# FP8 tokens and FP8 transpose ahead of the FFN, high-priority ordered convolution matmuls, and an earlier pipeline timetable

A Trainium2 kernel in Tile, reviewed for correctness before it was run.

## The reference

~~~python
import numpy as np
import jax
import jax.numpy as jnp
def _softmax(x, axis=-1):
    return jax.nn.softmax(x, axis=axis)
def _gelu(x):
    return jax.nn.gelu(x, approximate=True)
def _silu(x):
    return jax.nn.silu(x)
def _sigmoid(x):
    return jax.nn.sigmoid(x)
def _layernorm(x, axis=-1, eps=1e-5):
    m = jnp.mean(x, axis=axis, keepdims=True)
    v = jnp.var(x, axis=axis, keepdims=True)
    return (x - m) / jnp.sqrt(v + eps)
def _scatter_add(tgt, idx, src, axis=0):
    return tgt.at[idx].add(src)
def _segment_sum(src, seg, n):
    return jax.ops.segment_sum(src, seg, n)
kernel_name = 'mk_conv_attn_hybrid_d2_conv_nhwc96_61e016'
def setup_inputs(seed: int = 0):
    np.random.seed(seed)
    _w = jnp.asarray
    def _rec_inputs():
        import jax
        import jax.numpy as jnp
        _gk = jax.random.key(seed)
        x = 7.572e-06 + 1 * jax.random.normal(jax.random.fold_in(_gk, 1), (32, 56, 56, 96), jnp.float32)
        return x
    x = _rec_inputs()
    def _L0_conv_setup():
        import jax, jax.numpy as jnp
        import numpy as np
        D_MODEL = 96
        RATIO = 2
        D_INNER = D_MODEL * RATIO
        D_CONV = 3
        LN_EPS = 1e-05
        key = jax.random.key(seed)
        k = jax.random.split(key, 6)
        B, H, W = (32, 56, 56)
        x = jax.random.normal(k[0], (B, H, W, D_MODEL), dtype=jnp.float32)
        ln_w = jnp.ones((D_MODEL,), jnp.float32)
        ln_b = jnp.zeros((D_MODEL,), jnp.float32)
        w_in = jax.random.normal(k[1], (D_MODEL, 2 * D_INNER), jnp.float32) * (1.0 / np.sqrt(D_MODEL))
        b_in = jnp.zeros((2 * D_INNER,), jnp.float32)
        conv_w = jax.random.normal(k[2], (D_CONV, D_CONV, D_INNER, D_MODEL), jnp.float32) * (1.0 / np.sqrt(D_CONV * D_CONV * D_INNER))
        conv_b = jnp.zeros((D_MODEL,), jnp.float32)
        return {'x': x, 'ln_w': ln_w, 'ln_b': ln_b, 'w_in': w_in, 'b_in': b_in, 'conv_w': conv_w, 'conv_b': conv_b}
    _L0_conv_all = _L0_conv_setup()
    _L0_conv_in = {k: v for k, v in _L0_conv_all.items() if k in ('ln_w', 'ln_b', 'w_in', 'b_in', 'conv_w', 'conv_b', )}
    del _L0_conv_all
    def _L1_attn_setup():
        import jax, jax.numpy as jnp
        import numpy as np
        B, N, C, H = (32, 4096, 96, 192)
        EPS = 1e-05
        def _bn(v, gamma, beta, mean, var):
            return (v - mean) * (gamma / jnp.sqrt(var + EPS)) + beta
        key = jax.random.key(seed)
        ks = jax.random.split(key, 8)
        s = 0.05
        return {'x': jax.random.normal(ks[0], (B, N, C), dtype=jnp.float32), 'w1': jax.random.normal(ks[1], (H, C), dtype=jnp.float32) * s, 'bn1_gamma': jnp.ones((H,), jnp.float32), 'bn1_beta': jnp.zeros((H,), jnp.float32), 'bn1_mean': jnp.zeros((H,), jnp.float32), 'bn1_var': jnp.ones((H,), jnp.float32), 'r': jax.random.normal(ks[2], (H, H), dtype=jnp.float32) * s, 'i': jax.random.normal(ks[3], (H, H), dtype=jnp.float32) * s, 'rb': jax.random.normal(ks[4], (H,), dtype=jnp.float32) * s, 'ib': jax.random.normal(ks[5], (H,), dtype=jnp.float32) * s, 'w2': jax.random.normal(ks[6], (C, H), dtype=jnp.float32) * s, 'bn2_gamma': jnp.ones((C,), jnp.float32), 'bn2_beta': jnp.zeros((C,), jnp.float32), 'bn2_mean': jnp.zeros((C,), jnp.float32), 'bn2_var': jnp.ones((C,), jnp.float32)}
    _L1_attn_all = _L1_attn_setup()
    _L1_attn_in = {k: v for k, v in _L1_attn_all.items() if k in ('w1', 'bn1_gamma', 'bn1_beta', 'bn1_mean', 'bn1_var', 'r', 'i', 'rb', 'ib', 'w2', 'bn2_gamma', 'bn2_beta', 'bn2_mean', 'bn2_var', )}
    del _L1_attn_all
    def _L1_ffn_setup():
        import jax, jax.numpy as jnp
        import numpy as np
        def _float_quantize(x, exp_bits, man_bits):
            bias = 2 ** (exp_bits - 1) - 1
            _, e = jnp.frexp(x)
            e = e - 1
            e = jnp.maximum(e, 1 - bias)
            scale = jnp.exp2((e - man_bits).astype(x.dtype))
            q = jnp.round(x / scale) * scale
            max_val = jnp.asarray((2.0 - 2.0 ** (-man_bits)) * 2.0 ** bias, x.dtype)
            q = jnp.where(jnp.abs(q) > max_val, jnp.sign(q) * jnp.inf, q)
            return jnp.where(x == 0, jnp.zeros_like(x), q)
        EXP_MUL, MAN_MUL = (5, 2)
        EXP_ACC, MAN_ACC = (5, 10)
        q_mul = lambda x: _float_quantize(x, EXP_MUL, MAN_MUL)
        q_acc = lambda x: _float_quantize(x, EXP_ACC, MAN_ACC)
        def _qlinear(x, W, b):
            y = q_acc(jnp.einsum('bsk,nk->bsn', q_mul(x), q_mul(W)))
            return q_acc(y + q_mul(b))
        key = jax.random.key(seed)
        ks = jax.random.split(key, 5)
        n_embd, hidden = (96, 4 * 96)
        B, S = (16, 4096)
        s_in = 1.0 / np.sqrt(n_embd)
        s_h = 1.0 / np.sqrt(hidden)
        return {'x': jax.random.normal(ks[0], (B, S, n_embd), jnp.float32), 'W1': jax.random.normal(ks[1], (hidden, n_embd), jnp.float32) * s_in, 'b1': jax.random.normal(ks[2], (hidden,), jnp.float32) * s_in, 'W2': jax.random.normal(ks[3], (n_embd, hidden), jnp.float32) * s_h, 'b2': jax.random.normal(ks[4], (n_embd,), jnp.float32) * s_h}
    _L1_ffn_all = _L1_ffn_setup()
    _L1_ffn_in = {k: v for k, v in _L1_ffn_all.items() if k in ('W1', 'b1', 'W2', 'b2', )}
    del _L1_ffn_all
    return {
        "x": x,
        "L0_conv_ln_w": _L0_conv_in["ln_w"],
        "L0_conv_ln_b": _L0_conv_in["ln_b"],
        "L0_conv_w_in": _L0_conv_in["w_in"],
        "L0_conv_b_in": _L0_conv_in["b_in"],
        "L0_conv_conv_w": _L0_conv_in["conv_w"],
        "L0_conv_conv_b": _L0_conv_in["conv_b"],
        "L1_attn_w1": _L1_attn_in["w1"],
        "L1_attn_bn1_gamma": _L1_attn_in["bn1_gamma"],
        "L1_attn_bn1_beta": _L1_attn_in["bn1_beta"],
        "L1_attn_bn1_mean": _L1_attn_in["bn1_mean"],
        "L1_attn_bn1_var": _L1_attn_in["bn1_var"],
        "L1_attn_r": _L1_attn_in["r"],
        "L1_attn_i": _L1_attn_in["i"],
        "L1_attn_rb": _L1_attn_in["rb"],
        "L1_attn_ib": _L1_attn_in["ib"],
        "L1_attn_w2": _L1_attn_in["w2"],
        "L1_attn_bn2_gamma": _L1_attn_in["bn2_gamma"],
        "L1_attn_bn2_beta": _L1_attn_in["bn2_beta"],
        "L1_attn_bn2_mean": _L1_attn_in["bn2_mean"],
        "L1_attn_bn2_var": _L1_attn_in["bn2_var"],
        "L1_ffn_W1": _L1_ffn_in["W1"],
        "L1_ffn_b1": _L1_ffn_in["b1"],
        "L1_ffn_W2": _L1_ffn_in["W2"],
        "L1_ffn_b2": _L1_ffn_in["b2"],
    }
def reference(x, L0_conv_ln_w, L0_conv_ln_b, L0_conv_w_in, L0_conv_b_in, L0_conv_conv_w, L0_conv_conv_b, L1_attn_w1, L1_attn_bn1_gamma, L1_attn_bn1_beta, L1_attn_bn1_mean, L1_attn_bn1_var, L1_attn_r, L1_attn_i, L1_attn_rb, L1_attn_ib, L1_attn_w2, L1_attn_bn2_gamma, L1_attn_bn2_beta, L1_attn_bn2_mean, L1_attn_bn2_var, L1_ffn_W1, L1_ffn_b1, L1_ffn_W2, L1_ffn_b2):
    import jax
    import jax.numpy as jnp
    def _L0_conv_ref(x, ln_w, ln_b, w_in, b_in, conv_w, conv_b):
        import jax, jax.numpy as jnp
        import numpy as np
        D_MODEL = 96
        RATIO = 2
        D_INNER = D_MODEL * RATIO
        D_CONV = 3
        LN_EPS = 1e-05
        mu = jnp.mean(x, axis=-1, keepdims=True)
        var = jnp.mean(jnp.square(x - mu), axis=-1, keepdims=True)
        h = (x - mu) * jax.lax.rsqrt(var + LN_EPS) * ln_w + ln_b
        xz = jnp.einsum('bhwc,cd->bhwd', h, w_in) + b_in
        x1, z = jnp.split(xz, 2, axis=-1)
        y = jax.lax.conv_general_dilated(x1, conv_w, window_strides=(1, 1), padding='SAME', dimension_numbers=('NHWC', 'HWIO', 'NHWC')) + conv_b
        return x + jax.nn.silu(y)
    def _L1_attn_ref(x, w1, bn1_gamma, bn1_beta, bn1_mean, bn1_var, r, i, rb, ib, w2, bn2_gamma, bn2_beta, bn2_mean, bn2_var):
        import jax, jax.numpy as jnp
        import numpy as np
        B, N, C, H = (32, 4096, 96, 192)
        EPS = 1e-05
        def _bn(v, gamma, beta, mean, var):
            return (v - mean) * (gamma / jnp.sqrt(var + EPS)) + beta
        h = jnp.einsum('bnc,hc->bnh', x, w1)
        h = jax.nn.relu(_bn(h, bn1_gamma, bn1_beta, bn1_mean, bn1_var))
        X = jnp.fft.fft(h, axis=1, norm='ortho')
        rd = jnp.diagonal(r)
        idg = jnp.diagonal(i)
        xr = jax.nn.relu(X.real * rd - X.imag * idg + rb)
        xi = jax.nn.relu(X.imag * rd + X.real * idg + ib)
        y = jnp.fft.ifft(xr + 1j * xi, axis=1, norm='ortho').real.astype(jnp.float32)
        o = jnp.einsum('bnh,ch->bnc', y, w2)
        return _bn(o, bn2_gamma, bn2_beta, bn2_mean, bn2_var)
    def _L1_ffn_ref(x, W1, b1, W2, b2):
        import jax, jax.numpy as jnp
        import numpy as np
        def _float_quantize(x, exp_bits, man_bits):
            bias = 2 ** (exp_bits - 1) - 1
            _, e = jnp.frexp(x)
            e = e - 1
            e = jnp.maximum(e, 1 - bias)
            scale = jnp.exp2((e - man_bits).astype(x.dtype))
            q = jnp.round(x / scale) * scale
            max_val = jnp.asarray((2.0 - 2.0 ** (-man_bits)) * 2.0 ** bias, x.dtype)
            q = jnp.where(jnp.abs(q) > max_val, jnp.sign(q) * jnp.inf, q)
            return jnp.where(x == 0, jnp.zeros_like(x), q)
        EXP_MUL, MAN_MUL = (5, 2)
        EXP_ACC, MAN_ACC = (5, 10)
        q_mul = lambda x: _float_quantize(x, EXP_MUL, MAN_MUL)
        q_acc = lambda x: _float_quantize(x, EXP_ACC, MAN_ACC)
        def _qlinear(x, W, b):
            y = q_acc(jnp.einsum('bsk,nk->bsn', q_mul(x), q_mul(W)))
            return q_acc(y + q_mul(b))
        h = jax.nn.relu(_qlinear(x, W1, b1))
        y = _qlinear(h, W2, b2)
        return y
    def _gn(v, G=32, eps=1e-5):
        B_, H_, W_, C_ = v.shape
        g = v.reshape(B_, H_, W_, G, C_ // G)
        m = jnp.mean(g, axis=(1, 2, 4), keepdims=True)
        s = jnp.var(g, axis=(1, 2, 4), keepdims=True)
        return ((g - m) / jnp.sqrt(s + eps)).reshape(v.shape)
    def _ln_c(v, eps=1e-6):
        m = jnp.mean(v, axis=-1, keepdims=True)
        s = jnp.var(v, axis=-1, keepdims=True)
        return (v - m) / jnp.sqrt(s + eps)
    def _ln_t(v, eps=1e-5):
        m = jnp.mean(v, axis=-1, keepdims=True)
        s = jnp.var(v, axis=-1, keepdims=True)
        return (v - m) / jnp.sqrt(s + eps)
    def _to_tokens(v):
        B_, H_, W_, C_ = v.shape
        return v.reshape(B_, H_ * W_, C_)
    def _from_tokens(t, like):
        return t.reshape(like.shape)
    x = _L0_conv_ref(x, L0_conv_ln_w, L0_conv_ln_b, L0_conv_w_in, L0_conv_b_in, L0_conv_conv_w, L0_conv_conv_b)
    t = _to_tokens(x)
    t = t + _L1_attn_ref(_ln_t(t), L1_attn_w1, L1_attn_bn1_gamma, L1_attn_bn1_beta, L1_attn_bn1_mean, L1_attn_bn1_var, L1_attn_r, L1_attn_i, L1_attn_rb, L1_attn_ib, L1_attn_w2, L1_attn_bn2_gamma, L1_attn_bn2_beta, L1_attn_bn2_mean, L1_attn_bn2_var)
    t = t + _L1_ffn_ref(_ln_t(t), L1_ffn_W1, L1_ffn_b1, L1_ffn_W2, L1_ffn_b2)
    x = _from_tokens(t, x)
    return x
~~~

## The kernel before

This version passed the check below.

~~~python
from contextlib import ExitStack
import numpy as np
import concourse.bass as bass
import concourse.tile as tile
from concourse import mybir
from concourse.masks import make_identity
from concourse._compat import with_exitstack
F32 = mybir.dt.float32
F16 = mybir.dt.float16
F8 = mybir.dt.float8e5
AF = mybir.ActivationFunctionType
ALU = mybir.AluOpType
AX = mybir.AxisListType
C = 96
HW = 56
N = HW * HW
N1, N2 = 112, 28
S = 56
NP = S // 2
PG = 4
NS = NP // PG
UNITS = ((0, 8), (8, 16), (16, 24), (24, 28))
H = 192
FF = 384
WG, WC = HW // 4, 6
PAIRS = ((1, 3), (2, 4), (0, 5))
G4 = 4
NG = N2 // G4
EPS = 1e-5
LN_CHUNKS = ((0, 8), (8, 16), (16, 24), (24, 28))
NT, CT = 4, N2 // 4
CB, NR = 32, 3
HALVES = ((0, 4), (4, NG))
ORDER = [CT * t + g for g in range(NG) for t in range(NT)]
LN_W, LN_B, B_IN, BN1, BN2, NPAR = 0, 1, 2, 4, 12, 16
RD, IDG, RB, IB = range(4)
def width(p):
    return 2 * N2 + (p < UNITS[0][1])
def first(p):
    return 2 * (2 * N2 * p + min(p, UNITS[0][1]))
@with_exitstack
def hybrid_kernel(ctx: ExitStack, tc: tile.TileContext, x, par, spar, cpar, w_in, conv_w, w1, w2, fw1, fb1, fw2, fb2, fa, fb, ib, ia, rows6, out):
    nc = tc.nc
    nb = x.shape[0]
    const = ctx.enter_context(tc.tile_pool(name="const", bufs=1))
    ident = const.tile([128, 128], F32, name="ident")
    make_identity(nc, ident)
    mhalf = const.tile([N1, N2], F32, name="mhalf")
    nc.gpsimd.memset(mhalf, -0.5)
    fa_sb = const.tile([N1, 112], F32, name="fa_sb")
    ia_sb = const.tile([113, N1], F32, name="ia_sb")
    fb_sb = const.tile([112, first(NP)], F32, name="fb_sb")
    ib_sb = const.tile([114, NP, 112], F32, name="ib_sb")
    par_sb = const.tile([C, NPAR], F32, name="par_sb")
    spar_sb = const.tile([128, 2, 4], F32, name="spar_sb")
    cpar_sb = const.tile([128, NR], F32, name="cpar_sb")
    wv = const.tile([C + 1, WC, 3, C], F32, name="wv")
    rows6_sb = const.tile([N1, 2 * WC * WG], F32, name="rows6_sb")
    w1a = const.tile([C + 1, H], F32, name="w1a")
    w2x = const.tile([128, C], F32, name="w2x")
    w2y = const.tile([128, 2, C], F32, name="w2y")
    w1q = const.tile([C, FF], F8, name="w1q")
    w2q = const.tile([128, 3, C], F8, name="w2q")
    b1q = const.tile([128, 3], F32, name="b1q")
    b2q = const.tile([N1, G4, C], F16, name="b2q")
    xas = [const.tile([N1, 8, C + 1], F32, name=f"xa{i}") for i in range(2)]
    img = const.tile([C + 1, 2, N2 + 2, WC, WG], F32, name="img")
    ys = [const.tile([113, G4, C], F32, name=f"y{i}") for i in range(4)]
    scal = const.tile([128, 3, 2], F32, name="scal")
    xnp = ctx.enter_context(tc.tile_pool(name="xnp", bufs=2))
    sums = ctx.enter_context(tc.tile_pool(name="sums", bufs=8))
    stp = ctx.enter_context(tc.tile_pool(name="stp", bufs=3))
    psum = ctx.enter_context(tc.tile_pool(name="psum", bufs=1, space=bass.MemoryType.PSUM))
    psq = ctx.enter_context(tc.tile_pool(name="psq", bufs=2, space=bass.MemoryType.PSUM))
    def stats(t, kind, b, i):
        n = t.shape[1]
        name = f"{kind}_{b}_{i}"
        st = stp.tile([N1, n, 3], F32, tag=f"st{kind}", name=f"st_{name}")
        for j in range(0, n, 2):
            nc.vector.bn_stats(
                st[:, j : j + 2].rearrange("p j s -> p (j s)"), t[:, j : j + 2, :C].rearrange("p j c -> p c j")
            )
        var = stp.tile([N1, n], F32, tag="var", name=f"var_{name}")
        nc.vector.tensor_scalar(var, st[:, :, 2], 1.0 / C, EPS, ALU.mult, ALU.add)
        rs = sums.tile([N1, n], F32, tag=f"rs{kind}", name=f"rs_{name}")
        nc.gpsimd.tensor_tensor(rs, var, mhalf[:, :n], ALU.pow)
        return st[:, :, 1], var, rs
    def to_channels(xs, b, g, kind):
        rows = xs.shape[2]
        ps = psum.tile([rows, G4, N1], F32, tag="tp", name=f"tp_{kind}_{b}_{g}")
        for j in range(G4):
            nc.tensor.transpose(ps[:, j, :], xs[:, j, :], ident[:N1, :N1])
        return ps
    def image(xa, b, g, t0):
        ps = psq.tile([C + 1, 2, 2, WC * WG], F32, tag="q", name=f"im_{b}_{g}_{t0}")
        for j in range(2):
            nc.tensor.matmul(ps[:, j], xa[:, j, :], rows6_sb, start=True, stop=True)
        j0 = CT * t0 + g + 1
        nc.scalar.copy(img[:, :, j0 : j0 + CT + 1 : CT].rearrange("c h j k g -> c j h (k g)"), ps)
    def conv(s, b, r, part):
        ps = s[part] = psq.tile([128, 2, 2, CT, WG], F32, tag="q", name=f"cv_{b}_{r}_{part}")
        for at, k in enumerate(PAIRS[part]):
            for dx in range(3):
                for t in range(NT):
                    cols = img[:, :, CT * t + dx : CT * (t + 1) + dx, k, :]
                    w = wv[:, k, dx, r * CB : (r + 1) * CB]
                    nc.tensor.matmul(ps[t * CB : (t + 1) * CB, at], w, cols, start=(dx == 0), stop=(dx == 2))
        if part == 0:
            m = s["m"] = work.tile([128, 2, 2, CT, WG], F32, tag="m", name=f"m_{b}_{r}")
            nc.scalar.copy(m, s.pop(0))
    def conv_sums(s, b, r):
        m, ps = s.pop("m"), s.pop(1)
        sd = s["sd"] = work.tile([128, 2, 2, 2, CT, WG], F32, tag="sd", name=f"sd_{b}_{r}")
        nc.vector.tensor_tensor(sd[:, 0], m, ps, ALU.add)
        nc.vector.tensor_tensor(sd[:, 1], m, ps, ALU.subtract)
        s["y"] = work.tile([128, CT, WG, 4, 2], F32, tag="s", name=f"s_{b}_{r}")
        conv_row(s, 1, 1, 2.0)
        conv_row(s, 2, 0, 4.0)
    def conv_row(s, row, at, scale):
        y = s["y"][:, :, :, row, :].rearrange("c j g h -> c h j g")
        nc.vector.scalar_tensor_tensor(y, s["sd"][:, at, 1], scale, s["sd"][:, at, 0], ALU.mult, ALU.add)
    def conv_silu(s, r):
        sd = s["sd"]
        nc.vector.tensor_tensor(sd[:, :, 0], s.pop(2), sd[:, :, 0], ALU.add)
        conv_row(s, 0, 0, 1.0)
        conv_row(s, 3, 1, 8.0)
        nc.scalar.activation(s["y"], s["y"], AF.Silu, bias=cpar_sb[:, r : r + 1])
    def to_tokens(s, b, r, half):
        g0, g1 = HALVES[half]
        pt = psq.tile([N1, g1 - g0, 128], F32, tag="q", name=f"st_{b}_{r}_{half}")
        for g in range(g0, g1):
            nc.tensor.transpose(pt[:, g - g0, :], s[:, g].rearrange("c r i h -> c (r i h)"), ident)
        return pt
    def channels(xs, b, g):
        ps = to_channels(xs, b, g, "n2")
        n2t = w3.tile([C + 1, G4, N1], F32, tag="n2t", name=f"n2t_{b}_{g}")
        nc.scalar.copy(n2t, ps)
        return n2t
    def product_a(n2t, rs, b, g, j2):
        ph = psum2.tile([N1, 2, H], F32, tag="c", name=f"ph_{b}_{g}_{j2}")
        for j in range(2):
            nc.tensor.matmul(ph[:, j, :], n2t[:, 2 * j2 + j, :], w1a, start=True, stop=True)
        h = work.tile([N1, 2, H], F32, tag="h", name=f"h_{b}_{g}_{j2}")
        for j in range(2):
            nc.scalar.activation(h[:, j], ph[:, j], AF.Relu, scale=rs[:, 2 * j2 + j : 2 * j2 + j + 1])
        return h
    def transform_a(h, u, b, g, j2):
        pa = psum2.tile([112, 2, H], F32, tag="b", name=f"pa_{b}_{g}_{j2}")
        nc.tensor.matmul(pa, fa_sb, h, start=True, stop=True)
        nc.scalar.copy(u[:, 2 * j2 : 2 * j2 + 2, :], pa)
    def forward(ats, b, m, u):
        p0, p1 = UNITS[m]
        w = width(p0)
        n = PG if u < 2 else (p1 - p0) // 2
        px = psum2.tile([128, n, 2, w], F32, tag="c", name=f"px_{b}_{m}_{u}")
        for j in range(n):
            for half in range(1 if u < 2 else 2):
                p = p0 + u * PG + j if u < 2 else p0 + half * n + j
                rows = slice(0, 128) if u < 2 else slice(64 * half, 64 * half + 64)
                lhs = ats[p // PG][:, p % PG, :128] if u < 2 else ats[p // PG][:, p % PG, 128:]
                nc.tensor.matmul(px[rows, j], lhs, fb_sb[:, first(p) : first(p + 1)], start=True, stop=True)
        i = int(u == 2)
        idg, ibi = spar_sb[:, i, IDG : IDG + 1], spar_sb[:, i, IB : IB + 1]
        re, im = px[:, :, 0, :], px[:, :, 1, :]
        av = work.tile([128, 3, n, w], F32, tag="av", name=f"av_{b}_{m}_{u}")
        nc.scalar.activation(av[:, 0], im, AF.Abs, scale=idg)
        nc.scalar.activation(av[:, 2], re, AF.Identity, scale=idg, bias=ibi)
        nc.scalar.activation(av[:, 1], re, AF.Relu, scale=scal[:, 0, i : i + 1], bias=scal[:, 1, i : i + 1])
        return px, av
    def parts(px, av, b, m, u):
        i = int(u == 2)
        rd, mrd = spar_sb[:, i, RD : RD + 1], scal[:, 2, i : i + 1]
        re, im = px[:, :, 0, :], px[:, :, 1, :]
        sv = work.tile(list(av.shape), F32, tag="sv", name=f"sv_{b}_{m}_{u}")
        nc.vector.scalar_tensor_tensor(sv[:, 0], re, rd, av[:, 0], ALU.mult, ALU.add)
        nc.vector.scalar_tensor_tensor(sv[:, 1], im, mrd, av[:, 2], ALU.mult, ALU.add)
        nc.scalar.activation(sv[:, 1], sv[:, 1], AF.Relu)
        nc.vector.scalar_tensor_tensor(sv[:, 2], im, rd, av[:, 2], ALU.mult, ALU.add)
        return sv
    def relus(sv, av, gt, u):
        i, n = int(u == 2), av.shape[2]
        rb = spar_sb[:, i, RB : RB + 1]
        nc.vector.scalar_tensor_tensor(gt[:, u, :n, 0, :], sv[:, 0], rb, av[:, 1], ALU.add, ALU.max)
        nc.vector.scalar_tensor_tensor(gt[:, u, :n, 1, :], sv[:, 2], 0.0, sv[:, 1], ALU.max, ALU.subtract)
    def four(m, j0):
        p0, p1 = UNITS[m]
        return [[p0 + half * (p1 - p0) // 2 + j0 + j for j in range(2)] for half in range(2)]
    def product_w2(gt, b, m, j0):
        k = 2 * width(UNITS[m][0])
        pg = psum2.tile([k, 2, 2, C], F32, tag="b", name=f"pg_{b}_{m}_{j0}")
        for j in range(2):
            lhs = gt[:, 2, j0 + j].rearrange("c r k -> c (r k)")
            nc.tensor.matmul(pg[:, :, j, :], lhs, w2y, start=True, stop=False, skip_group_check=True)
            for half in range(2):
                p = four(m, j0)[half][j] - UNITS[m][0]
                lhs = gt[:, p // PG, p % PG].rearrange("c r k -> c (r k)")
                nc.tensor.matmul(pg[:, half, j, :], lhs, w2x, start=False, stop=True, skip_group_check=True)
        gw = work.tile([k, 2, 2, C], F32, tag="gw", name=f"gw_{b}_{m}_{j0}")
        nc.scalar.copy(gw.rearrange("k h j c -> k (h j c)"), pg.rearrange("k h j c -> k (h j c)"))
        return gw
    def inverse(gw, b, m, j0):
        pe = psum2.tile([112, 2, 2, C], F32, tag="b", name=f"pe_{b}_{m}_{j0}")
        for half, ps in enumerate(four(m, j0)):
            for j, p in enumerate(ps):
                nc.tensor.matmul(pe[:, half, j, :], ib_sb[: gw.shape[0], p, :], gw[:, half, j, :], start=True, stop=True)
        es = work.tile([112, 2, 2, C], F32, tag="es", name=f"es_{b}_{m}_{j0}")
        nc.scalar.copy(es.rearrange("k h j c -> k (h j c)"), pe.rearrange("k h j c -> k (h j c)"))
        return es
    def transform_out(y, b, g):
        py = psum2.tile([N1, G4, C], F32, tag="c", name=f"py_{b}_{g}")
        nc.tensor.matmul(py, ia_sb, y, start=True, stop=True)
        return py
    def ffn_tokens(xs, b, g):
        ps = to_channels(xs, b, g, "n3")
        n3t = work.tile([C, G4 * N1], F8, tag="n3t", name=f"n3t_{b}_{g}")
        nc.scalar.copy(n3t, ps.rearrange("c j p -> c (j p)"), saturate=False)
        return n3t
    def ffn_in(n3t, b, g, k):
        pf = psum.tile([128, G4 * N1], F32, tag="a", name=f"pf_{b}_{g}_{k}")
        nc.tensor.matmul(pf, w1q[:, k * 128 : (k + 1) * 128], n3t, start=True, stop=True)
        h1 = w3.tile([128, G4 * N1], F16, tag="h1", name=f"h1_{b}_{g}_{k}")
        nc.scalar.copy(h1, pf)
        return h1
    def ffn_relu(h1, hq, b, g, k):
        h2 = w3.tile([128, G4 * N1], F16, tag="h2", name=f"h2_{b}_{g}_{k}")
        if b == nb - 1 and k:
            nc.scalar.activation(h2, h1, AF.Relu, bias=b1q[:, k : k + 1])
        else:
            nc.vector.tensor_scalar(h2, h1, b1q[:, k : k + 1], 0.0, ALU.add, ALU.max)
        nc.vector.tensor_copy(hq[:, k, :], h2, saturate=False)
    def ffn_out(hq, b, g):
        po = psum2.tile([N1, G4, C], F32, tag="b", name=f"po_{b}_{g}")
        for j in range(G4):
            for k in range(3):
                nc.tensor.matmul(
                    po[:, j, :], hq[:, k, j * N1 : (j + 1) * N1], w2q[:, k, :], start=(k == 0), stop=(k == 2)
                )
        y1 = work.tile([N1, G4, C], F16, tag="y1", name=f"y1_{b}_{g}")
        nc.scalar.copy(y1, po)
        return y1
    def ffn_add(y1, tg, b, g):
        y2 = work.tile([N1, G4, C], F16, tag="y2", name=f"y2_{b}_{g}")
        nc.vector.tensor_tensor(y2, y1, b2q, ALU.add)
        nc.vector.tensor_tensor(tg, tg, y2, ALU.add)
    class Image:
        def __init__(self, b):
            self.b = b
            self.tokens = x[b].rearrange("(p j) c -> p j c", j=N2)
            self.result = out[b].rearrange("(p j) c -> p j c", j=N2)
            self.t, self.s, self.n2t, self.hq = {}, {}, {}, {}
            self.u, self.at, self.gt, self.gw, self.held = {}, {}, {}, {}, {}
            self.xa, self.xc, self.rs, self.xl, self.y, self.norm = {}, {}, {}, {}, {}, {}
        def load(self, half):
            n = G4 * (HALVES[half][1] - HALVES[half][0])
            self.t[half] = tpool.tile([N1, n, C + 1], F32, tag=f"t{half}", name=f"t_{self.b}_{half}")
            j0 = G4 * HALVES[half][0]
            nc.sync.dma_start(self.t[half][:, :, :C], self.tokens[:, j0 : j0 + n, :])
        def chunk(self, i):
            j0, j1 = LN_CHUNKS[i]
            return self.t[i // 2][:, i % 2 * 8 : i % 2 * 8 + j1 - j0, :]
        def group(self, g):
            return self.t[g // 4][:, g % 4 * G4 : (g % 4 + 1) * G4, :]
    def ended(g):
        return [g // 2] if g % 2 or g == NG - 1 else []
    def fetch(im, i):
        j0, j1 = LN_CHUNKS[i]
        tag, bufs = ("xn", 2) if im.b == 0 and i == 3 else ("xl", 3)
        im.xl[i] = xnp.tile([N1, j1 - j0, C], F32, tag=tag, bufs=bufs, name=f"xl_{im.b}_{i}")
        nc.sync.dma_start(im.xl[i], im.tokens[:, j0:j1, :])
    def take_in(im, i):
        xl = im.xl.pop(i)
        n = xl.shape[1]
        _, _, rs = stats(xl, "a", im.b, i)
        im.xa[i] = xas[(im.b * len(LN_CHUNKS) + i) % len(xas)]
        nc.vector.tensor_tensor(im.xa[i][:, :n, :C], xl, rs.unsqueeze(2).to_broadcast([N1, n, C]), ALU.mult)
    def make_image(im, i, j):
        g, t0 = divmod(LN_CHUNKS[i][0] + j, NT)
        image(im.xa[i][:, j : j + 2], im.b, g, t0)
    def make_seam(im):
        nc.scalar.copy(img[:, 1, 0], img[:, 0, N2])
        nc.scalar.copy(img[:, 0, N2 + 1], img[:, 1, 1])
    def conv_part(im, r, part):
        if part == 0:
            im.s[r] = {}
        conv(im.s[r], im.b, r, part)
    def conv_first(im, r):
        conv_sums(im.s[r], im.b, r)
    def conv_last(im, r):
        conv_silu(im.s[r], r)
    def conv_tokens(im, r, half):
        im.held["st", r, half] = to_tokens(im.s[r]["y"], im.b, r, half)
    def conv_end(im, r, half):
        t = im.t[half][:, :, r * CB : (r + 1) * CB]
        st = im.held.pop(("st", r, half)).rearrange("p j (t c) -> p (j t) c", c=CB)
        nc.vector.tensor_tensor(t, st, t, ALU.add)
    def norm_b(im, i):
        im.rs[i] = stats(im.chunk(i), "b", im.b, i)
    def deviation(im, i):
        _, var, rs = im.rs[i]
        nc.vector.tensor_tensor(im.chunk(i)[:, :, C], var, rs, ALU.mult)
    def tokens_a(im, g):
        im.n2t[g] = channels(im.group(g), im.b, g)
    def forth(im, g, j2):
        rs = im.rs[g // 2][2][:, g % 2 * G4 : (g % 2 + 1) * G4]
        im.held["h", g, j2] = product_a(im.n2t[g], rs, im.b, g, j2)
    def forth_a(im, g, j2):
        if g + j2 == 0:
            im.da = dram.tile([N2, 112, H], F32, tag="da", name=f"da_{im.b}")
        if j2 == 0:
            im.u[g] = w3.tile([112, G4, H], F32, tag="u", name=f"u_{im.b}_{g}")
        transform_a(im.held.pop(("h", g, j2)), im.u[g], im.b, g, j2)
    def store_a(im, g):
        nc.sync.dma_start(im.da[g * G4 : (g + 1) * G4].rearrange("n m c -> m n c"), im.u.pop(g))
    def fetch_a(im, g):
        if g < NS:
            im.at[g] = w3.tile([112, PG, H], F32, tag="at", name=f"at_{im.b}_{g}")
            rows = im.da.rearrange("n (k p) c -> (n k) p c", p=NP)
            nc.sync.dma_start(im.at[g], rows[:, g * PG : (g + 1) * PG, :])
    def second(im, m, u):
        im.held["px", m, u] = forward(im.at, im.b, m, u)
        if u == 2:
            for g in range(UNITS[m][0] // PG, UNITS[m][1] // PG):
                im.at.pop(g)
    def second_parts(im, m, u):
        px, av = im.held.pop(("px", m, u))
        im.held["sv", m, u] = parts(px, av, im.b, m, u), av
    def second_relus(im, m, u):
        if u == 0:
            w = width(UNITS[m][0])
            im.gt[m] = work.tile([128, 3, PG, 2, w], F32, tag="gt", name=f"gt_{im.b}_{m}")
        relus(*im.held.pop(("sv", m, u)), im.gt[m], u)
    def second_w2(im, m, j0):
        im.gw[m, j0] = product_w2(im.gt[m], im.b, m, j0)
    def second_back(im, m, j0):
        if m + j0 == 0:
            im.de = dram.tile([NP, 112, C], F32, tag="de", name=f"de_{im.b}")
        im.held["es", m, j0] = inverse(im.gw.pop((m, j0)), im.b, m, j0)
    def store_back(im, m, j0):
        p0, p1 = UNITS[m]
        es = im.held.pop(("es", m, j0))
        rows = im.de[p0:p1].rearrange("(h j) m c -> m h j c", h=2)
        for half in range(2):
            nc.sync.dma_start(rows[:, half, j0 : j0 + 2], es[:, half])
    def fetch_y(im, g):
        if g < NG:
            im.y[g] = ys[(im.b * NG + g) % len(ys)]
            rows = im.de.rearrange("p (k n) c -> (p k) n c", n=N2)
            nc.sync.dma_start(im.y[g][:112], rows[:, g * G4 : (g + 1) * G4, :])
    def back(im, g):
        im.held["py", g] = transform_out(im.y.pop(g), im.b, g)
    def back_end(im, g):
        tg = im.group(g)[:, :, :C]
        nc.vector.tensor_tensor(tg, im.held.pop(("py", g)), tg, ALU.add)
        for i in ended(g):
            mu, _, rs = stats(im.chunk(i), "c", im.b, i)
            im.norm[i] = mu, None, rs
    def normal(im, g, j):
        i = g // 2
        if j == 0:
            im.xc[g] = xnp.tile([N1, G4, C], F32, tag="xn", name=f"xn_{im.b}_{g}")
        mu, _, rs = im.norm[i]
        xc = im.xc[g]
        for j in (j, j + 1):
            at = g % 2 * G4 + j
            nc.vector.tensor_scalar(xc[:, j], im.chunk(i)[:, at, :C], mu[:, at : at + 1], rs[:, at : at + 1], ALU.subtract, ALU.mult)
    def ffn_start(im, g):
        im.held["n3", g] = ffn_tokens(im.xc.pop(g), im.b, g)
    def ffn_first(im, g, k):
        im.held["h1", g, k] = ffn_in(im.held["n3", g], im.b, g, k)
    def ffn_middle(im, g, k):
        if k == 0:
            im.hq[g] = w3.tile([128, 3, G4 * N1], F8, tag="hq", name=f"hq_{im.b}_{g}")
        ffn_relu(im.held.pop(("h1", g, k)), im.hq[g], im.b, g, k)
    def ffn_second(im, g):
        im.held["y1", g] = ffn_out(im.hq.pop(g), im.b, g)
    def ffn_end(im, g):
        ffn_add(im.held.pop(("y1", g)), im.group(g)[:, :, :C], im.b, g)
    def store(im, g):
        nc.sync.dma_start(im.result[:, g * G4 : (g + 1) * G4, :], im.group(g)[:, :, :C])
    order = []
    def plan(b):
        im = Image(b)
        def put(when, f, *args):
            order.append((8 * b + when, len(order), lambda: f(im, *args)))
        for i, (j0, j1) in enumerate(LN_CHUNKS):
            at = CONV - 2.45 + 0.7 * i
            put(at - (2.8 if b else 12), fetch, i)
            put(at - 0.55, take_in, i)
            for j in range(0, j1 - j0, 2):
                put(at + 0.08 * j, make_image, i, j)
            put(CONV + 5.7 + 1.5 * i, norm_b, i)
            put(FIRST + 2 * i - 0.6, deviation, i)
        put(CONV - 0.1, make_seam)
        put(CONV, load, 0)
        put(CONV + 1.25, load, 1)
        for r in range(NR):
            at = CONV + 1.85 * r
            for part, when in enumerate((0, 0.5, 1.1)):
                put(at + when, conv_part, r, part)
            put(at + 0.72, conv_first, r)
            put(at + 1.32, conv_last, r)
            for half in range(2):
                put(at + 1.72 + 0.23 * half, conv_tokens, r, half)
                put(at + 1.87 + 0.23 * half, conv_end, r, half)
        for g in range(NG):
            at = FIRST + g
            put(at - 0.35, tokens_a, g)
            for j2 in range(2):
                put(at + 0.15 + 0.6 * j2, forth, g, j2)
                put(at + 0.42 + 0.58 * j2, forth_a, g, j2)
            put(at + 1.2, store_a, g)
            at = BACK + g
            put(max(BACK - 0.6, at - 2.9), fetch_y, g)
            put(at, back, g)
            put(at + 0.15, back_end, g)
            at = FFN + g
            put(at - 0.7, normal, g, 0)
            put(at - 0.55, normal, g, 2)
            put(at - 0.35, ffn_start, g)
            for k in range(3):
                put(at + 0.28 * k, ffn_first, g, k)
                put(at + 0.28 * k + 0.17, ffn_middle, g, k)
            put(at + 1.0, ffn_second, g)
            put(at + 1.15, ffn_end, g)
            put(at + 1.5, store, g)
        for g in range(NS):
            put(max(FIRST + 7.4, g - (1.4 if g % 2 else 2.2)), fetch_a, g)
        for m, (p0, p1) in enumerate(UNITS):
            both = p1 - p0 > PG
            for at, u in ((0, 0), (0.62, 1), (1.25, 2)) if both else ((0, 0), (0.62, 2)):
                at += 2 * m + (0.14 if m + u == 0 else 0)
                put(at, second, m, u)
                put(at + 0.22, second_parts, m, u)
                put(at + 0.42, second_relus, m, u)
            for j0 in range(0, (p1 - p0) // 2, 2):
                at = 2 * m + (2 if both else 1.3) + 0.2 * j0
                put(at, second_w2, m, j0)
                put(at + 0.2, second_back, m, j0)
                put(at + 0.4, store_back, m, j0)
    def load(im, half):
        im.load(half)
    CONV, FIRST, BACK, FFN = -14.7, -8, 8.5, 10.85
    for b in range(nb):
        plan(b)
    order.sort(key=lambda step: step[:2])
    def run(until):
        while order and order[0][0] < until:
            order.pop(0)[2]()
    for xa in xas:
        nc.gpsimd.memset(xa[:, :, C : C + 1], 1.0)
    nc.gpsimd.memset(img[:, 0, 0], 0.0)
    nc.gpsimd.memset(img[:, 1, N2 + 1], 0.0)
    nc.scalar.dma_start(rows6_sb, rows6)
    run(CONV)
    with tc.tile_pool(name="setup", bufs=1) as sp, tc.tile_pool(
        name="setup_ps", bufs=2, space=bass.MemoryType.PSUM
    ) as spp:
        nc.sync.dma_start(par_sb, par)
        nc.sync.dma_start(spar_sb, spar)
        nc.sync.dma_start(cpar_sb, cpar)
        win = sp.tile([C, H], F32, name="win")
        nc.sync.dma_start(win, w_in)
        cw = sp.tile([C, 2, 9, C], F32, name="cw")
        for g in range(2):
            nc.scalar.dma_start(cw[:, g], conv_w.rearrange("k (g d) o -> g d k o", g=2)[g])
        centre = sp.tile([C, C], F32, name="centre")
        nc.vector.tensor_scalar(centre, ident[:C, :C], -1.0 / C, None, ALU.add)
        diag = sp.tile([C, C + 1], F32, name="diag")
        nc.vector.tensor_scalar(diag[:, :C], centre, par_sb[:, LN_W : LN_W + 1], None, ALU.mult)
        nc.vector.tensor_copy(diag[:, C : C + 1], par_sb[:, LN_B : LN_B + 1])
        wt = sp.tile([C, 2, C + 1], F32, name="wt")
        for g in range(2):
            ps = spp.tile([128, 512], F32, tag="ps", name=f"ps_wt{g}")
            nc.tensor.matmul(ps[:C, : C + 1], win[:, g * C : (g + 1) * C], diag, start=True, stop=True)
            nc.vector.tensor_copy(wt[:, g, :], ps[:C, : C + 1])
            nc.vector.tensor_tensor(
                wt[:, g, C : C + 1], wt[:, g, C : C + 1], par_sb[:, B_IN + g : B_IN + g + 1], ALU.add
            )
        weff = sp.tile([C + 1, 9, C], F32, name="weff")
        for k in range(9):
            ps = spp.tile([128, 512], F32, tag="ps", name=f"ps_we{k}")
            for g in range(2):
                nc.tensor.matmul(ps[: C + 1, :C], wt[:, g, :], cw[:, g, k, :], start=(g == 0), stop=(g == 1))
            nc.vector.tensor_copy(weff[:, k, :], ps[: C + 1, :C])
        r0, r1, r2 = (weff[:, 3 * y : 3 * y + 3, :] for y in range(3))
        even = sp.tile([C + 1, 3, C], F32, name="even")
        nc.vector.tensor_scalar(wv[:, 0], r0, 0.25, None, ALU.mult)
        nc.vector.tensor_copy(wv[:, 5], r2)
        for k, s0, s1 in ((1, -1.0 / 6, -1.0 / 6), (3, 1.0 / 24, 1.0 / 12)):
            nc.vector.tensor_scalar(even, r0, s0, None, ALU.mult)
            nc.vector.scalar_tensor_tensor(even, r2, s0 if k == 1 else 4 * s0, even, ALU.mult, ALU.add)
            nc.vector.scalar_tensor_tensor(wv[:, k], r1, s1, even, ALU.mult, ALU.add)
            nc.vector.scalar_tensor_tensor(wv[:, k + 1], r1, -s1, even, ALU.mult, ALU.add)
        def bn_fold(scale, bias, at, n):
            p = par_sb[:, at : at + 4 * n]
            nc.vector.tensor_scalar(scale, p[:, 3 * n : 4 * n], EPS, None, ALU.add)
            nc.gpsimd.tensor_tensor(scale, scale, mhalf[:C, :n], ALU.pow)
            nc.vector.tensor_tensor(scale, scale, p[:, 0:n], ALU.mult)
            nc.vector.tensor_tensor(bias, p[:, 2 * n : 3 * n], scale, ALU.mult)
            nc.vector.tensor_tensor(bias, p[:, n : 2 * n], bias, ALU.subtract)
        s1 = sp.tile([C, 2], F32, name="s1")
        o1 = sp.tile([C, 2], F32, name="o1")
        bn_fold(s1, o1, BN1, 2)
        w1s = sp.tile([C, 2, C + 1], F32, name="w1s")
        nc.sync.dma_start(w1s[:, :, :C], w1.rearrange("(g h) c -> h g c", g=2))
        for g in range(2):
            nc.vector.tensor_scalar(w1s[:, g, :C], w1s[:, g, :C], s1[:, g : g + 1], None, ALU.mult)
            nc.vector.tensor_copy(w1s[:, g, C : C + 1], o1[:, g : g + 1])
            ps = spp.tile([128, 512], F32, tag="ps", name=f"ps_w1{g}")
            nc.tensor.transpose(ps[: C + 1, :C], w1s[:, g, :], ident[:C, :C])
            nc.vector.tensor_copy(w1a[:, g * C : (g + 1) * C], ps[: C + 1, :C])
        ps = spp.tile([128, 512], F32, tag="ps", name="ps_w1c")
        nc.tensor.matmul(ps[:C, :H], centre, w1a[:C], start=True, stop=True)
        nc.vector.tensor_copy(w1a[:C], ps[:C, :H])
        s2 = sp.tile([C, 1], F32, name="s2")
        o2 = sp.tile([C, 1], F32, name="o2")
        bn_fold(s2, o2, BN2, 1)
        w2s = sp.tile([C, 256], F32, name="w2s")
        nc.sync.dma_start(w2s[:, :H], w2)
        nc.vector.tensor_scalar(w2s[:, :H], w2s[:, :H], s2, None, ALU.mult)
        nc.vector.tensor_copy(w2s[:, H:], w2s[:, 128:H])
        nc.vector.memset(w2y, 0.0)
        for g in range(2):
            ps = spp.tile([128, 512], F32, tag="ps", name=f"ps_w2{g}")
            nc.tensor.transpose(ps[:, :C], w2s[:, g * 128 : (g + 1) * 128], ident[:C, :C])
            if g == 0:
                nc.vector.tensor_copy(w2x, ps[:, :C])
            else:
                for i in range(2):
                    nc.vector.tensor_copy(w2y[64 * i : 64 * i + 64, i, :], ps[64 * i : 64 * i + 64, :C])
        ps = spp.tile([128, 512], F32, tag="ps", name="ps_o2")
        nc.tensor.transpose(ps[:1, :C], o2, ident[:C, :C])
        row = sp.tile([1, G4, C], F32, name="row")
        for i in range(G4):
            nc.vector.tensor_copy(row[:, i, :], ps[:1, :C])
        for y in ys:
            nc.sync.dma_start(y[112:113], row)
        nc.vector.tensor_scalar(scal[:, 0, :], spar_sb[:, :, RD], 2.0, None, ALU.mult)
        nc.vector.tensor_scalar(scal[:, 1, :], spar_sb[:, :, RB], 2.0, None, ALU.mult)
        nc.vector.tensor_scalar(scal[:, 2, :], spar_sb[:, :, RD], -1.0, None, ALU.mult)
        f1 = sp.tile([128, 3, C], F32, name="f1")
        nc.sync.dma_start(f1, fw1.rearrange("(k h) c -> h k c", k=3))
        f2 = sp.tile([C, FF], F32, name="f2")
        nc.sync.dma_start(f2, fw2)
        for k in range(3):
            ps = spp.tile([128, 512], F32, tag="ps", name=f"ps_f1{k}")
            nc.tensor.transpose(ps[:C, :128], f1[:, k, :], ident)
            nc.vector.tensor_copy(w1q[:, k * 128 : (k + 1) * 128], ps[:C, :128], saturate=False)
            ps = spp.tile([128, 512], F32, tag="ps", name=f"ps_f2{k}")
            nc.tensor.transpose(ps[:128, :C], f2[:, k * 128 : (k + 1) * 128], ident[:C, :C])
            nc.vector.tensor_copy(w2q[:, k, :], ps[:128, :C], saturate=False)
        b1 = sp.tile([128, 3], F32, name="b1")
        nc.sync.dma_start(b1, fb1)
        b18 = sp.tile([128, 3], F8, name="b18")
        nc.vector.tensor_copy(b18, b1, saturate=False)
        nc.vector.tensor_copy(b1q, b18)
        b2 = sp.tile([N1, C], F32, name="b2")
        nc.sync.dma_start(b2, fb2.partition_broadcast(N1).squeeze(1))
        b28 = sp.tile([N1, C], F8, name="b28")
        nc.vector.tensor_copy(b28, b2, saturate=False)
        for i in range(G4):
            nc.vector.tensor_copy(b2q[:, i, :], b28)
        nc.sync.dma_start(fa_sb, fa)
        nc.sync.dma_start(ia_sb, ia)
        nc.sync.dma_start(fb_sb, fb)
        nc.scalar.dma_start(ib_sb, ib)
    tpool = ctx.enter_context(tc.tile_pool(name="tpool", bufs=4))
    work = ctx.enter_context(tc.tile_pool(name="work", bufs=2))
    w3 = ctx.enter_context(tc.tile_pool(name="w3", bufs=3))
    psum2 = ctx.enter_context(tc.tile_pool(name="psum2", bufs=2, space=bass.MemoryType.PSUM))
    dram = ctx.enter_context(tc.tile_pool(name="dram", bufs=2, space=bass.MemoryType.DRAM))
    run(8 * nb + 24)
def dft_tables():
    n1 = np.arange(N1)
    s = np.arange(S)
    th = 2 * np.pi * np.outer(n1, s) / N1
    fa = np.stack([np.cos(th), -np.sin(th)], -1)
    fa[:, 0, 1] = np.cos(np.pi * n1)
    fa = fa.reshape(N1, NP, 2, 2).transpose(0, 2, 3, 1)
    w = np.stack([np.cos(th), -np.sin(th)], -1)
    w[:, 0, 1] = np.cos(np.pi * n1)
    ia = np.concatenate([w.transpose(1, 2, 0).reshape(2 * S, N1), np.ones((1, N1))])
    n2 = np.arange(N2)
    fb = np.zeros((N2, 2, 2, first(NP)))
    ib = np.zeros((114, NP, 2, 2, N2))
    for p in range(NP):
        f, v = np.zeros((N2, 2, 2, 2, width(p))), np.zeros((2, width(p), 2, 2, N2))
        for at in range(width(p)):
            q, k2 = divmod(at, N2)
            k1 = 2 * p + q
            lone = None
            if p == 0 and q != 1:
                lone = int(q == 0 and k2 >= N2 // 2)
                k1, k2 = lone * S, N2 // 2 if q else k2 - lone * N2 // 2
            elif q == 2:
                continue
            k = k1 + N1 * k2
            ph = 2 * np.pi * (k * n2 % N) / N
            co, si = np.cos(ph) / HW, np.sin(ph) / HW
            if k == 0 or 2 * k == N:
                si = np.zeros(N2)
            once = 0.5 if k == 0 or 2 * k == N else 1.0
            if lone is None:
                f[:, q, 0, 0, at], f[:, q, 1, 0, at] = co, si
                f[:, q, 0, 1, at], f[:, q, 1, 1, at] = -si, co
                v[0, at, q, 0], v[1, at, q, 0] = co, -si
                v[0, at, q, 1], v[1, at, q, 1] = si, co
            else:
                f[:, 0, lone, 0, at], f[:, 0, lone, 1, at] = co, -si
                v[0, at, 0, lone], v[1, at, 0, lone] = once * co, -si
        fb[..., first(p) : first(p + 1)] = f.reshape(N2, 2, 2, -1)
        ib[: 2 * width(p), p] = v.reshape(-1, 2, 2, N2)
    sums = np.array(
        [
            [4, 0, -5, 0, 1, 0],
            [0, -4, -4, 1, 1, 0],
            [0, 4, -4, -1, 1, 0],
            [0, -2, -1, 2, 1, 0],
            [0, 2, -1, -2, 1, 0],
            [0, 4, 0, -5, 0, 1],
        ]
    )
    rows6 = np.zeros((HW, 2, 2, WC, WG))
    for g in range(WG):
        for i in range(6):
            r = 4 * g + i - 1
            if 0 <= r < HW:
                for h in range(2):
                    rows6[r, h, h, :, g] = sums[:, i]
    fb, ib = fb[ORDER], ib[..., ORDER]
    tables = fa.reshape(N1, 112), fb.reshape(112, -1), ib.reshape(114, NP, 112), ia, rows6.reshape(N1, -1)
    return [np.ascontiguousarray(a, np.float32) for a in tables]
def kernel(**inputs):
    import concourse.bacc as bacc
    from concourse.bass_utils import run_bass_kernel_spmd
    a = {k: np.asarray(v) for k, v in inputs.items()}
    nb = a["x"].shape[0]
    def halves(v):
        return v.reshape(2, C).T
    par = [a["L0_conv_ln_w"], a["L0_conv_ln_b"], halves(a["L0_conv_b_in"][:H])]
    par += [halves(a[f"L1_attn_bn1_{k}"]) for k in ("gamma", "beta", "mean", "var")]
    par += [a[f"L1_attn_bn2_{k}"] for k in ("gamma", "beta", "mean", "var")]
    spar = [np.diagonal(a["L1_attn_r"]), np.diagonal(a["L1_attn_i"]), a["L1_attn_rb"], a["L1_attn_ib"]]
    spar = [np.stack([v[:128], np.tile(v[128:], 2)], 1) for v in spar]
    fa, fb, ib, ia, rows6 = dft_tables()
    arrays = {
        "x": a["x"].reshape(nb, N1, N2, C)[:, :, ORDER].reshape(nb, N, C),
        "par": np.concatenate([v.reshape(C, -1) for v in par], 1),
        "spar": np.stack(spar, 2),
        "cpar": np.tile(a["L0_conv_conv_b"].reshape(NR, 1, CB), (1, NT, 1)).reshape(NR, 128).T,
        "w_in": a["L0_conv_w_in"][:, :H],
        "conv_w": a["L0_conv_conv_w"].reshape(9, H, C),
        "w1": a["L1_attn_w1"],
        "w2": a["L1_attn_w2"],
        "fw1": a["L1_ffn_W1"],
        "fb1": a["L1_ffn_b1"].reshape(3, 128).T,
        "fw2": a["L1_ffn_W2"],
        "fb2": a["L1_ffn_b2"].reshape(1, C),
        "fa": fa,
        "fb": fb,
        "ib": ib,
        "ia": ia,
        "rows6": rows6,
    }
    nc = bacc.Bacc("TRN2", target_bir_lowering=False, num_devices=1)
    feed, args = {}, []
    for name, v in arrays.items():
        v = np.ascontiguousarray(v)
        feed[f"in_{name}"] = v
        args.append(nc.dram_tensor(f"in_{name}", v.shape, mybir.dt.from_np(v.dtype), kind="ExternalInput").ap())
    args.append(nc.dram_tensor("out_0", (nb, N, C), F32, kind="ExternalOutput").ap())
    with tile.TileContext(nc, schedule_with_timeline_sim=True) as tc:
        hybrid_kernel(tc, *args)
    r = run_bass_kernel_spmd(nc, [feed], core_ids=[0])
    out = r.results[0]["out_0"].reshape(nb, N1, N2, C)
    return out[:, :, np.argsort(ORDER)].reshape(nb, HW, HW, C)
~~~

## The change

The normalised FFN input is now rounded to FP8 as it is produced. It is turned to channel-major by an FP8 matmul against an FP8 identity, which replaces the FP32 transpose. The convolution matmuls after the first of each part get high priority and are kept in program order, so that the tensor engine runs them as one dense burst. With these savings the convolution, first-transform, back-transform and FFN stages move 0.2 to 0.25 units earlier in the software pipeline.

~~~diff
--- before.py
+++ after.py
@@ -44,8 +44,10 @@
     nb = x.shape[0]
     const = ctx.enter_context(tc.tile_pool(name="const", bufs=1))
     ident = const.tile([128, 128], F32, name="ident")
     make_identity(nc, ident)
+    ident8 = const.tile([N1, N1], F8, name="ident8")
+    nc.vector.tensor_copy(ident8, ident[:N1, :N1], saturate=False)
     mhalf = const.tile([N1, N2], F32, name="mhalf")
     nc.gpsimd.memset(mhalf, -0.5)
     fa_sb = const.tile([N1, 112], F32, name="fa_sb")
     ia_sb = const.tile([113, N1], F32, name="ia_sb")
@@ -88,9 +90,12 @@
     def to_channels(xs, b, g, kind):
         rows = xs.shape[2]
         ps = psum.tile([rows, G4, N1], F32, tag="tp", name=f"tp_{kind}_{b}_{g}")
         for j in range(G4):
-            nc.tensor.transpose(ps[:, j, :], xs[:, j, :], ident[:N1, :N1])
+            if xs.dtype == F8:
+                nc.tensor.matmul(ps[:, j, :], xs[:, j, :], ident8, start=True, stop=True)
+            else:
+                nc.tensor.transpose(ps[:, j, :], xs[:, j, :], ident[:N1, :N1])
         return ps
     def image(xa, b, g, t0):
         ps = psq.tile([C + 1, 2, 2, WC * WG], F32, tag="q", name=f"im_{b}_{g}_{t0}")
         for j in range(2):
@@ -103,9 +108,14 @@
             for dx in range(3):
                 for t in range(NT):
                     cols = img[:, :, CT * t + dx : CT * (t + 1) + dx, k, :]
                     w = wv[:, k, dx, r * CB : (r + 1) * CB]
-                    nc.tensor.matmul(ps[t * CB : (t + 1) * CB, at], w, cols, start=(dx == 0), stop=(dx == 2))
+                    args = ps[t * CB : (t + 1) * CB, at], w, cols
+                    if at + dx + t == 0:
+                        nc.tensor.matmul(*args, start=True, stop=False)
+                        continue
+                    with tc.high_priority():
+                        tc.keep_in_program_order(nc.tensor.matmul(*args, start=(dx == 0), stop=(dx == 2)))
         if part == 0:
             m = s["m"] = work.tile([128, 2, 2, CT, WG], F32, tag="m", name=f"m_{b}_{r}")
             nc.scalar.copy(m, s.pop(0))
     def conv_sums(s, b, r):
@@ -356,14 +366,14 @@
             im.norm[i] = mu, None, rs
     def normal(im, g, j):
         i = g // 2
         if j == 0:
-            im.xc[g] = xnp.tile([N1, G4, C], F32, tag="xn", name=f"xn_{im.b}_{g}")
+            im.xc[g] = xnp.tile([N1, G4, C], F8, tag="xn", name=f"xn_{im.b}_{g}")
         mu, _, rs = im.norm[i]
         xc = im.xc[g]
         for j in (j, j + 1):
             at = g % 2 * G4 + j
-            nc.vector.tensor_scalar(xc[:, j], im.chunk(i)[:, at, :C], mu[:, at : at + 1], rs[:, at : at + 1], ALU.subtract, ALU.mult)
+            nc.vector.tensor_scalar(xc[:, j], im.chunk(i)[:, at, :C], mu[:, at : at + 1], rs[:, at : at + 1], ALU.subtract, ALU.mult, saturate=False)
     def ffn_start(im, g):
         im.held["n3", g] = ffn_tokens(im.xc.pop(g), im.b, g)
     def ffn_first(im, g, k):
         im.held["h1", g, k] = ffn_in(im.held["n3", g], im.b, g, k)
@@ -438,9 +448,9 @@
                 put(at + 0.2, second_back, m, j0)
                 put(at + 0.4, store_back, m, j0)
     def load(im, half):
         im.load(half)
-    CONV, FIRST, BACK, FFN = -14.7, -8, 8.5, 10.85
+    CONV, FIRST, BACK, FFN = -14.95, -8.25, 8.3, 10.65
     for b in range(nb):
         plan(b)
     order.sort(key=lambda step: step[:2])
     def run(until):
~~~

## The check

The check is the build for the chip, then a run in the instruction-level simulator with its race detector on. The run must end, and the outputs must be finite and agree with the reference within bounds. The ways it can end:

A. it passes
B. a data race: two accesses to the same memory (SBUF, PSUM or DRAM) that nothing orders, a PSUM bank conflict among them
C. a semaphore race: a wait that different increments can meet, or an increment or clear that is not ordered with a wait and can change what the wait sees
D. deadlock or hang: instructions wait on each other for ever, whether the build finds the cycle, the simulator stops, or the run times out
E. NaN or inf turns up in an output or on the way
F. wrong values: finite, but they differ from the reference by more than the check allows
G. a read of memory that was never written or still holds another tile's data, or an access out of bounds
H. the build refuses the kernel: no space, an operand or instruction that the hardware rules do not allow, or a check of the builder such as low-precision accumulation
I. the chip stops the program with an error

## The review, before the run

**Timetable: the DRAM tile `de`.** This is the riskiest place. `store_back` writes `im.de`, and `fetch_y` reads every `p` row of it (`rows = im.de.rearrange("p (k n) c -> (p k) n c", n=N2)`). Tile orders the two by trace order, so every store must be traced before the first fetch.

The last store is unit `m = 3`, at `6 + 1.3 + 0.4`. The first three fetches sit at `max(BACK - 0.6, at - 2.9)`. With `BACK = 8.5` that was 7.9 against 7.7. With `BACK = 8.3` both are nominally 7.7, so floating point decides.

Count in units of 2^-50. The store time rounds to 8669429282688205 and the fetch time (8.3 − 0.6) to 8669429282688206. The sort key is `8 * b + when`, so the one-unit gap must survive the addition:

- b = 0: 205 before 206, correct.
- b = 1 (spacing 2): the store ends in …196 and the fetch in …198, correct.
- b = 2 and b = 3 (spacing 4): the stores go to …188 and …180. The fetches are half-way cases that go to even, …192 and …184. Both are correct.
- b = 4 (spacing 8): …173 and …174 both round to 44698226301652176. The keys are equal.
- For b = 5 to 31 the spacing is 8, 16 or 32 units, and the two remain equal.

On equal times `len(order)` decides. `plan` puts `fetch_y` in the `NG` loop, before the `UNITS` loop puts `store_back`. From the fifth image on, the fetches of groups 0, 1 and 2 are therefore traced before `store_back(3, 0)`.

They read `de[24:28]` before this image has written it. The pool has `bufs=2`, so those bytes hold the tile of image b − 2. Tile then sees only a write-after-read, which makes the store wait for the fetch. The batch is 32, so 28 images are affected. A run with four images or fewer would not show it.

The fetch waits for this image's earlier stores, so a race report is less likely than a refused read. If DRAM tiles are not covered by that rule, the values are finite and come from another image, so they could be wrong or lie inside the bounds.

**Other orderings under the new constants.**
- `store_a` ends at FIRST + 7.2 and `fetch_a` starts at FIRST + 7.4: safe.
- `CONV` and `FIRST` move together, so the `q` slots, `xas` and `img` keep their relative order.
- The `t1` slot is stored last at 18.15 and loaded again at 18.3: safe.
- `ys` has four buffers; group 4 is fetched at 9.4, after `back` of group 0 at 8.3: safe.
- Tag `c` has two slots. `px` is held for 0.22 and `py` for 0.15. `ph` is written at 0.5 + g and 0.9 + g, never while both are held.

**Convolution matmuls.** Both `at` halves take 1568 bytes of one bank. A `start=True` clears the written bits of the bank in its quadrants (Trainium skill, PSUM page), so `at = 1` must not start before `at = 0` ends. Program order and the same-bank dependency keep that. The first matmul still claims the slot at normal priority. The remaining doubt is the builder call `keep_in_program_order`.

**FP8 path.** `out = xs.T @ ident8` gives `[96, 112]` in an FP32 PSUM tile of 1792 bytes, which is one bank. A one-hot product is exact, so the later copy to F8 changes nothing. The rounding happens once, as before. `ident8` is written over its full extent before use.

**Shared tag `xn`.** It now mixes F32 and F8 tiles. Slots take the larger size, and the F32 tile is consumed long before the first F8 one.

**Space.** SBUF comes to roughly 212,000 of about 212,800 bytes per partition with `ident8` included. It is tight but fits. PSUM stays at eight banks.

**Least trusted:** `BACK = 8.3` against the `BACK - 0.6` in `fetch_y`.

A 0.15, B 0.05, C 0.01, D 0.05, E 0.05, F 0.15, G 0.48, H 0.05, I 0.01

Forecast: G

## The result

The version produced NaN or inf.

~~~text
NonfiniteError: de_4_6876 has 6144 nan elements, 14.285714285714285%
~~~

## The repair

A later version passed the same check. Against the failing version:

~~~diff
--- before.py
+++ after.py
@@ -420,7 +420,7 @@
                 put(at + 0.42 + 0.58 * j2, forth_a, g, j2)
             put(at + 1.2, store_a, g)
             at = BACK + g
-            put(max(BACK - 0.6, at - 2.9), fetch_y, g)
+            put(max(7.8, at - 2.9), fetch_y, g)
             put(at, back, g)
             put(at + 0.15, back_end, g)
             at = FFN + g
~~~

## Why

**The fault.** Two steps whose relative order decides correctness were given the same time. `store_back(3, 0)` is planned at `2 * m + 1.3 + 0.4`, nominally 7.7. It is the only step that writes `de[24:28]`, because unit 3 is `(24, 28)` and its only `j0` is 0. `fetch_y` reads every `p` row of `de` and is planned at `max(BACK - 0.6, at - 2.9)`.

With `BACK = 8.5` the fetches of groups 0, 1 and 2 came at 7.9. With `BACK = 8.3` their other term is 5.4, 6.4 and 7.4, so all three come at `8.3 - 0.6`, which is also nominally 7.7.

**The tie.** In floating point the fetch time is one unit of 2^-50 above the store time. The sort key is `8 * b + when`, and larger keys have coarser spacing. For images 0 to 3 the gap survives the rounding. For image 4 the keys are near 39.7, where the spacing is eight such units. The store ends in …173 and the fetch in …174, and both round to …176.

On equal keys `len(order)` decides. `plan` puts `fetch_y` in the `NG` loop, before `store_back` in the `UNITS` loop. The fetch is then traced first. Tile orders accesses by the order in which they are traced, so it records no dependency of the fetch on the later store and lets the fetch read rows that this image has not written.

**The message.** One fetch reads 112 rows of 4 × 96 elements, which is 43,008. The rows are `(p k)` with `k` running over 4, so `p` = 24 to 27 covers 16 rows. That is 16 × 4 × 96 = 6144 elements, and 6144 / 43,008 is one seventh, 14.2857%. The name `de_4_…` comes from `name=f"de_{im.b}"`, so it is image 4, the first image with a tie.

**The repair.** `max(7.8, at - 2.9)` puts the first three fetches 0.1 after the last store. A gap of 0.1 survives the addition of `8 * b` for every image. The store is then traced first and Tile makes the fetch wait for it. This is a cure, not a silenced check. It holds only while unit 3's store stays below 7.8, since nothing ties the constant to it.

The repair changes one line and the version passed. The FP8 tokens, the FP8 transpose, the ordered convolution matmuls and `CONV`, `FIRST`, `BACK` and `FFN` stayed as they were, so with the fetch time mended none of them makes this check fail. `BACK = 8.3` was at fault only together with the `BACK - 0.6` in `fetch_y`.

**Not settled.** The message does not say which of the three fetches was reported. It also does not show why the unwritten rows read as NaN and not as the older tile's values, although the pool has `bufs=2`. Whether a DRAM slot is refilled when it passes to a new tile, or is not shared, is not visible.

## On a chip

Yes, it would do harm: the built order lets the fetch read `de[24:28]` before the store of the same image, so the inverse transform uses whatever bytes lie there. If those bytes are finite, the output would be wrong with no error. This rests on the code; no chip run is shown.

## The review in hindsight

The review found the cause: the tie between `store_back(3, 0)` and `fetch_y`, the rounding of the keys, the first affected image (b = 4) and the exact rows. The decisive step was carrying the one-unit gap through `8 * b + when` image by image. Stopping at image 0, where the order is right, would have closed the suspicion wrongly.

It chose another letter, G at 0.48, and gave E only 0.05. The step that went wrong is "so those bytes hold the tile of image b − 2", and after it "If DRAM tiles are not covered by that rule, the values are finite". It took for granted that an unwritten part of a DRAM tile holds old finite data, and so its text weighed a race report, a refused read and wrong values, but not NaN.

No line of the code shows what a reused DRAM slot holds. The simulator fills memory that was never written with NaN, so a read of rows not written for this tile left NaN open as well. That outcome deserved a share close to G's.

## What to carry to other kernels

When a schedule is a sorted list of times, a change to one constant can turn a gap into a tie. For every writer and reader of the same buffer, work out both times again, and do it with the offset of each trip added, because a gap of one rounding unit can disappear as the key grows. Look at what breaks a tie, and leave a margin far larger than rounding between a store and the fetch that needs it. A tool that orders accesses by trace order cannot restore a dependency that was traced backwards.
